# A change to a kernel

A Trainium2 kernel in Tile for eight cores. Each change is traced through the code before it is run; then its result is given, and at the end why.

## The inputs

From the reference program:

~~~python
kernel_name = 'mk_hybrid_d1_jaxref_r8_4687b9'
~~~

The reference program's inputs, by name, type and shape, before any split over the cores:

~~~text
L0_attn_a_inputs: bfloat16 [2, 1024, 512]
L0_attn_a_conv_w: bfloat16 [3, 512, 384]
L0_attn_a_conv_b: bfloat16 [384]
L0_attn_a_wq: bfloat16 [128, 16, 64]
L0_attn_a_bq: bfloat16 [16, 64]
L0_attn_a_wk: bfloat16 [128, 16, 64]
L0_attn_a_bk: bfloat16 [16, 64]
L0_attn_a_wv: bfloat16 [128, 16, 64]
L0_attn_a_bv: bfloat16 [16, 64]
L0_attn_a_wo: bfloat16 [16, 64, 128]
L0_attn_a_bo: bfloat16 [128]
L0_attn_a_proj_w: bfloat16 [128, 512]
L0_attn_a_proj_b: bfloat16 [512]
L0_attn_b_weight_qkv: bfloat16 [6144, 512]
L0_attn_b_weight_proj: bfloat16 [512, 4096]
L0_ffn_gate_w: bfloat16 [16, 512]
L0_ffn_u: bfloat16 [896, 512]
L0_ffn_g: bfloat16 [896, 512]
L0_ffn_d: bfloat16 [512, 896]
~~~

## The kernel

This version passes the check below.

~~~python
import numpy as np
import concourse.bass as bass
import concourse.tile as tile
from concourse import mybir
from concourse.masks import make_identity
BF = mybir.dt.bfloat16
H = mybir.dt.float16
F32 = mybir.dt.float32
U32 = mybir.dt.uint32
ALU = mybir.AluOpType
AF = mybir.ActivationFunctionType
AX = mybir.AxisListType
ET = mybir.EngineType
GROUPS = [list(range(8))]
EPS = 1e-5
NEG = -1e9
def input_shard_spec():
    return {}
class Event:
    def __init__(self):
        self.t = None
def merge(streams, t=0.0):
    st = [dict(g=g, ready=t, wait=None) for g in streams]
    last = {id(s): t for s in st}
    while st:
        for s in st:
            if s["wait"] is not None and s["wait"].t is not None:
                s["ready"] = max(s["ready"], s["wait"].t)
                s["wait"] = None
        live = [s for s in st if s["wait"] is None]
        assert live, "streams wait for each other"
        now = [s for s in live if s["ready"] <= t]
        s = now[0] if now else min(live, key=lambda q: q["ready"])
        t = max(t, s["ready"])
        try:
            y = next(s["g"])
        except StopIteration:
            st.remove(s)
            continue
        if isinstance(y, Event):
            s["wait"] = y
        elif isinstance(y, float):
            s["ready"] = max(s["ready"], y)
        elif y[0] == "set":
            y[1].t = s["ready"] + y[2]
        else:
            t += y[0]
            s["ready"] = t + y[1]
    return t
def cols(n):
    return n / 1.95
def kernel(tc, ins, outs):
    nc = tc.nc
    x_in = ins["L0_attn_a_inputs"]
    out = outs[0]
    edge = np.ones((8, 4, 1), np.float32)
    edge[0, 0:2] = 0.0
    edge[7, 2:4] = 0.0
    edge_t = nc.inline_tensor(edge, name="edge_mask")
    with (
        tc.sbuf_pool(name="wts", bufs=1) as wp_,
        tc.sbuf_pool(name="act", bufs=1) as ap_,
        tc.sbuf_pool(name="rot", bufs=2) as rp,
        tc.sbuf_pool(name="rot1", bufs=1) as r1,
        tc.psum_pool(name="ps", bufs=8) as pp,
        tc.sbuf_pool(name="sh", bufs=1) as sh,
    ):
        class Region:
            def __init__(self, at=0):
                self.at = at
            def tile(self, shape, dt, name):
                t = sh.tile(shape, dt, name=name, offset=self.at)
                n = int(np.prod(shape[1:])) * mybir.dt.size(dt)
                self.at += (n + 31) // 32 * 32
                return t
        aa, ab = Region(), Region()
        def bank(dt=F32, n=512):
            return pp.tile([128, n], dt, name="bank", tag="bank")
        cw = aa.tile([128, 12, 384], BF, name="cw")
        cwv = ins["L0_attn_a_conv_w"][:, :, :].rearrange("k (c p) f -> p (k c) f", p=128)
        def load_cw(eng, k):
            eng.dma_start(out=cw[:, 4 * k : 4 * k + 4, :], in_=cwv[:, 4 * k : 4 * k + 4, :])
        load_cw(nc.scalar, 1)
        pid = nc.sync.partition_id()
        xb = wp_.tile([128, 2, 512], BF, name="xb")
        for n in range(2):
            nc.sync.dma_start(out=xb[:, n, :], in_=x_in[n, bass.ds(pid * 128, 128), :])
        xh = wp_.tile([4, 512], BF, name="xh")
        lft = (pid * 128 + 1023) % 1024
        rgt = (pid * 128 + 128) % 1024
        nc.sync.dma_start(out=xh[0:2, :], in_=x_in[:, bass.ds(lft, 1), :].rearrange("n p f -> (n p) f"))
        nc.sync.dma_start(out=xh[2:4, :], in_=x_in[:, bass.ds(rgt, 1), :].rearrange("n p f -> (n p) f"))
        msk = wp_.tile([4, 1], F32, name="msk")
        nc.sync.dma_start(out=msk[:], in_=edge_t[bass.ds(pid, 1), :, :].rearrange("a p f -> (a p) f"))
        load_cw(nc.sync, 0)
        load_cw(nc.sync, 2)
        bst = wp_.tile([20, 128], BF, name="bst")
        nc.scalar.dma_start(out=bst[0:3, :], in_=ins["L0_attn_a_conv_b"][:].rearrange("(c p) -> c p", p=128))
        for i, nm in enumerate(("bq", "bv")):
            nc.scalar.dma_start(
                out=bst[3 + 8 * i : 11 + 8 * i, :],
                in_=ins["L0_attn_a_" + nm][:, :].rearrange("(c a) e -> c (a e)", a=2),
            )
        nc.scalar.dma_start(out=bst[19:20, :], in_=ins["L0_attn_a_bo"][:].unsqueeze(0))
        wqkv_a = []
        for nm in ("wq", "wk", "wv"):
            t = aa.tile([128, 1024], BF, name=nm)
            nc.sync.dma_start(out=t[:], in_=ins["L0_attn_a_" + nm][:, :, :].rearrange("d h e -> d (h e)"))
            wqkv_a.append(t)
        wq, wk, wv = wqkv_a
        wo = aa.tile([128, 8, 128], BF, name="wo")
        nc.sync.dma_start(
            out=wo[:], in_=ins["L0_attn_a_wo"][:, :, :].rearrange("(c a) e d -> (a e) c d", a=2)
        )
        pw = wp_.tile([128, 512], BF, name="pw")
        nc.sync.dma_start(out=pw[:], in_=ins["L0_attn_a_proj_w"][:, :])
        pb = wp_.tile([128, 512], BF, name="pb")
        nc.sync.dma_start(out=pb[:], in_=ins["L0_attn_a_proj_b"][:].unsqueeze(0).to_broadcast([128, 512]))
        gate = wp_.tile([128, 4, 16], BF, name="gate")
        nc.sync.dma_start_transpose(gate[:], ins["L0_ffn_gate_w"][:, :])
        gw = wp_.tile([128, 4, 896], BF, name="gw")
        uw = wp_.tile([128, 4, 896], BF, name="uw")
        dw = wp_.tile([128, 7, 512], BF, name="dw")
        nc.sync.dma_start_transpose(gw[:], ins["L0_ffn_g"][:, :])
        nc.sync.dma_start_transpose(uw[:], ins["L0_ffn_u"][:, :])
        nc.sync.dma_start_transpose(dw[:], ins["L0_ffn_d"][:, :])
        qkvT, wpT = [], []
        for g in range(8):
            t = wp_.tile([128, 4, 768], BF, name=f"qkvT{g}")
            nc.sync.dma_start_transpose(t[:], ins["L0_attn_b_weight_qkv"][g * 768 : (g + 1) * 768, :])
            qkvT.append(t)
        for g in range(8):
            t = wp_.tile([128, 4, 512], BF, name=f"wpT{g}")
            nc.sync.dma_start_transpose(t[:], ins["L0_attn_b_weight_proj"][:, g * 512 : (g + 1) * 512])
            wpT.append(t)
        ones = wp_.tile([128, 512], BF, name="ones")
        nc.vector.memset(ones[:], 1.0)
        mhalf = wp_.tile([128, 4], F32, name="mhalf")
        nc.vector.memset(mhalf[:], -0.5)
        mv0 = wp_.tile([128, 3, 2], F32, name="mv0")
        nc.vector.memset(mv0[:], 1.0)
        kz = aa.tile([128, 8, 2, 256], H, name="kz")
        nc.vector.memset(kz[0:64, :, 1, :], 0.0)
        nc.vector.memset(kz[64:128, :, 0, :], 0.0)
        ident = wp_.tile([128, 128], BF, name="ident")
        make_identity(nc, ident[:])
        idh = wp_.tile([128, 128], H, name="idh")
        nc.gpsimd.tensor_copy(idh[:], ident[:])
        cm = wp_.tile([128, 128], BF, name="cm")
        nc.gpsimd.memset(cm[:], 0.0)
        nc.gpsimd.affine_select(cm[:], cm[:], pattern=[[-1, 128]], base=0, channel_multiplier=1,
                                compare_op=ALU.is_ge, fill=NEG)
        vaug = aa.tile([128, 2, 16, 65], H, name="vaug")
        nc.gpsimd.memset(vaug[:, :, :, 64:65], 1.0)
        warm = wp_.tile([128, 1], F32, name="warm")
        nc.scalar.activation(warm[:], mhalf[:, 0:1], AF.Exp)
        def norm(xt, dst, P=128, mask=None):
            st = rp.tile([128, 6], F32, name="st")
            mv = rp.tile([128, 2], F32, name="mv")
            ve = rp.tile([128, 1], F32, name="ve")
            rs = rp.tile([128, 1], F32, name="rs")
            nc.vector.bn_stats(st[:P], xt)
            nc.vector.bn_aggr(mv[:P], st[:P])
            nc.vector.tensor_scalar_add(ve[:P], mv[:P, 1:2], EPS)
            nc.gpsimd.tensor_tensor(rs[:P], ve[:P], mhalf[:P, 0:1], op=ALU.pow)
            if mask is not None:
                nc.vector.tensor_mul(rs[:P], rs[:P], mask)
            nc.vector.tensor_scalar(dst, xt, mv[:P, 0:1], rs[:P], ALU.subtract, ALU.mult)
        def xpose(xn, dstT):
            pt = bank(H, 1024)
            for h in range(4):
                nc.tensor.transpose(pt[:, h * 128 : (h + 1) * 128], xn[:, h * 128 : (h + 1) * 128], idh[:])
            nc.scalar.copy(dstT, pt[:, 0:512].rearrange("p (c t) -> p c t", c=4))
        LN_LAT = 3300.0
        def norm_T(xt, dstT, tag):
            xn = rp.tile([128, 512], H, name="xn" + tag)
            norm(xt, xn[:])
            yield 0.0, LN_LAT
            xpose(xn, dstT)
            yield cols(512), 800.0
        order = tc.manual_schedule(engines={ET.PE})
        order.__enter__()
        pwarm = bank()
        for i in range(10):
            nc.tensor.matmul(pwarm[:], ones[:, 0:128], ones[:], start=True, stop=True)
        xnT = aa.tile([128, 4, 2, 130], H, name="xnT")
        xhn = aa.tile([4, 512], H, name="xhn")
        xn0 = [rp.tile([128, 512], H, name=f"xn{n}") for n in range(2)]
        rs0 = wp_.tile([128, 3], F32, name="rs0")
        ve0 = wp_.tile([128, 3], F32, name="ve0")
        def stats0(i, xt, P=128):
            st = wp_.tile([128, 6], F32, name=f"st0_{i}")
            nc.vector.bn_stats(st[:P], xt)
            nc.vector.bn_aggr(mv0[:P, i, :], st[:P])
        def rstd0(sl, n):
            nc.vector.tensor_scalar_add(ve0[:, sl], mv0[:, sl, 1], EPS)
            nc.gpsimd.tensor_tensor(rs0[:, sl], ve0[:, sl], mhalf[:, 0:n], op=ALU.pow)
        stats0(0, xb[:, 0, :])
        rstd0(slice(0, 1), 1)
        stats0(1, xb[:, 1, :])
        stats0(2, xh[:], P=4)
        rstd0(slice(1, 3), 2)
        nc.vector.tensor_scalar(xn0[0][:], xb[:, 0, :], mv0[:, 0, 0:1], rs0[:, 0:1], ALU.subtract, ALU.mult)
        xpose(xn0[0], xnT[:, :, 0, 1:129])
        nc.vector.tensor_scalar(xn0[1][:], xb[:, 1, :], mv0[:, 1, 0:1], rs0[:, 1:2], ALU.subtract, ALU.mult)
        xpose(xn0[1], xnT[:, :, 1, 1:129])
        nc.vector.tensor_mul(rs0[0:4, 2:3], rs0[0:4, 2:3], msk[:])
        nc.vector.tensor_scalar(xhn[:], xh[:], mv0[0:4, 2, 0:1], rs0[0:4, 2:3], ALU.subtract, ALU.mult)
        pth = bank(H, 1024)
        for h in range(4):
            nc.tensor.transpose(pth[:, h * 4 : h * 4 + 4], xhn[:, h * 128 : (h + 1) * 128], idh[0:4, 0:4])
        pthv = pth[:, 0:16].rearrange("p (c s n) -> p c s n", c=4, s=2)
        nc.vector.tensor_copy(xnT[:, :, :, 0], pthv[:, :, 0, :])
        nc.vector.tensor_copy(xnT[:, :, :, 129], pthv[:, :, 1, :])
        pbt = bank(BF, 1024)
        nc.tensor.transpose(pbt[:, 0:20], bst[:, :], ident[0:20, 0:20])
        bT = wp_.tile([128, 20], F32, name="bT")
        nc.vector.tensor_copy(bT[:], pbt[:, 0:20])
        bTb = wp_.tile([128, 8], H, name="bTb")
        nc.vector.tensor_copy(bTb[:], pbt[:, 11:19])
        bq8 = wp_.tile([128, 8], F32, name="bq8")
        nc.vector.tensor_scalar_mul(bq8[:], bT[:, 3:11], 0.125)
        xc = aa.tile([128, 3, 256], H, name="xc")
        pcs = [bank() for _ in range(3)]
        for k in (1, 0, 2):
            for c in range(3):
                for h in range(4):
                    nc.tensor.matmul(
                        pcs[c][:, 0:256].rearrange("p (n t) -> p n t", n=2),
                        cw[:, 4 * k + h, c * 128 : (c + 1) * 128],
                        xnT[:, h, :, k : k + 128],
                        start=(k == 1 and h == 0), stop=(k == 2 and h == 3),
                    )
        for c in range(3):
            nc.scalar.activation(xc[:, c, :], pcs[c][:, 0:256], AF.Identity, bias=bT[:, c : c + 1])
        bo2 = wp_.tile([128, 1], F32, name="bo2")
        xres = [aa.tile([128, 512], F32, name=f"xres{n}") for n in range(2)]
        wpad = [ap_.tile([128, 128], H, name=f"wpad{n}") for n in range(2)]
        exq = wp_.tile([128, 896], BF, name="exq")
        qT = aa.tile([128, 8, 256], H, name="qT")
        ev_qk = [Event() for _ in range(4)]
        ev_v = [Event() for _ in range(2)]
        def s_qkv():
            def v(n):
                for hh in range(2):
                    pv = bank()
                    nc.tensor.matmul(pv[:], xc[:, 2, n * 128 : (n + 1) * 128], wv[:, hh * 512 : (hh + 1) * 512],
                                     start=True, stop=True)
                    nc.vector.tensor_copy(vaug[:, n, hh * 8 : hh * 8 + 8, 0:64],
                                          pv[:].rearrange("p (h e) -> p h e", e=64))
                yield cols(1024), 0.0
                yield "set", ev_v[n], 1500.0
            for cc in range(4):
                pq, pk = bank(), bank()
                for j in range(2):
                    c = 2 * cc + j
                    nc.tensor.matmul(pq[:, j * 256 : (j + 1) * 256], wq[:, c * 128 : (c + 1) * 128], xc[:, 0, :],
                                     start=True, stop=True)
                for j in range(2):
                    c = 2 * cc + j
                    nc.tensor.matmul(pk[:, j * 256 : (j + 1) * 256], wk[:, c * 128 : (c + 1) * 128], xc[:, 1, :],
                                     start=True, stop=True)
                for j in range(2):
                    c = 2 * cc + j
                    nc.scalar.activation(qT[:, c, :], pq[:, j * 256 : (j + 1) * 256], AF.Identity,
                                         bias=bq8[:, c : c + 1], scale=0.125)
                kv = pk[:].rearrange("p (a t) -> p a t", a=2)
                nc.vector.tensor_copy(kz[0:64, 2 * cc : 2 * cc + 2, 0, :], kv[0:64])
                nc.scalar.copy(kz[64:128, 2 * cc : 2 * cc + 2, 1, :], kv[64:128])
                yield cols(1024), 250.0
                yield "set", ev_qk[cc], 1200.0
                if cc == 1:
                    yield from v(1)
            yield from v(0)
            pbo = bank()
            for c in range(8):
                nc.tensor.matmul(pbo[:, 0:1], wo[:, c, :], bTb[:, c : c + 1], start=(c == 0), stop=(c == 7))
            nc.vector.tensor_add(bo2[:], pbo[:, 0:1], bT[:, 19:20])
            yield 250.0, 0.0
            for n in (1, 0):
                nc.gpsimd.tensor_add(xres[n][:], xb[:, n, :], pb[:])
            for n in range(2):
                nc.gpsimd.memset(wpad[n][:], 0.0)
            nc.gpsimd.memset(exq[:], 1.0)
            nc.gpsimd.affine_select(exq[:], exq[:], pattern=[[1, 896]], base=0, channel_multiplier=-56,
                                    compare_op=ALU.is_ge, fill=0.0)
            nc.gpsimd.affine_select(exq[:], exq[:], pattern=[[-1, 896]], base=55, channel_multiplier=56,
                                    compare_op=ALU.is_ge, fill=0.0)
        x1 = [ap_.tile([128, 512], F32, name=f"x1_{n}") for n in range(2)]
        x2 = [ap_.tile([128, 512], F32, name=f"x2_{n}") for n in range(2)]
        x3 = [ap_.tile([128, 512], F32, name=f"x3_{n}") for n in range(2)]
        osb = [aa.tile([128, 1024], H, name=f"osb{n}") for n in range(2)]
        oT = [aa.tile([128, 8, 128], H, name=f"oT{n}") for n in range(2)]
        units = [(n, g) for n in (1, 0) for g in range(4)]
        ev_s = {u: Event() for u in units}
        ev_t = {u: Event() for u in units}
        ev_o = {u: Event() for u in units}
        pr = [aa.tile([128, 4, 128], H, name=f"pr{i}") for i in range(3)]
        pT = [aa.tile([128, 4, 128], H, name=f"pT{i}") for i in range(3)]
        PACE = 1150.0
        def s_score():
            for i, (n, gq) in enumerate(units):
                tok = slice(n * 128, n * 128 + 128)
                yield ev_qk[gq]
                s = bank()
                sv = s[:].rearrange("p (a b) -> p a b", a=4)
                nc.tensor.matmul(sv, ident[:], cm[:].unsqueeze(1).to_broadcast([128, 4, 128]), start=True, stop=False)
                for j in range(2):
                    c = 2 * gq + j
                    nc.tensor.matmul(s[:, j * 256 : (j + 1) * 256].rearrange("p (a b) -> p a b", a=2),
                                     qT[:, c, tok], kz[:, c, :, tok], start=False, stop=(j == 1))
                mn = rp.tile([128, 4], F32, name="mn")
                nc.vector.tensor_reduce(out=mn[:], in_=sv, axis=AX.X, op=ALU.max, negate=True)
                for j in range(4):
                    nc.scalar.activation(pr[i % 3][:, j, :], sv[:, j, :], AF.Exp, bias=mn[:, j : j + 1])
                yield cols(1024), PACE - cols(1024)
                yield "set", ev_s[n, gq], 1000.0
        def s_ptrans():
            for i, u in enumerate(units):
                yield ev_s[u]
                pt = bank(H, 1024)
                for j in range(4):
                    nc.tensor.transpose(pt[:, j * 128 : (j + 1) * 128], pr[i % 3][:, j, :], idh[:])
                ptv = pt[:, 0:512].rearrange("p (a t) -> p a t", a=4)
                nc.scalar.copy(pT[i % 3][:], ptv)
                yield cols(512), 0.0
                yield "set", ev_t[u], 900.0
        def s_pv():
            for i, (n, gq) in enumerate(units):
                yield ev_t[n, gq]
                yield ev_v[n]
                o = bank()
                for j in range(4):
                    nc.tensor.matmul(o[:, j * 65 : j * 65 + 65], pT[i % 3][:, j, :], vaug[:, n, 4 * gq + j, :],
                                     start=True, stop=True)
                ov = o[:, 0:260].rearrange("p (a e) -> p a e", e=65)
                rc = rp.tile([128, 4, 1], F32, name="rc")
                nc.vector.reciprocal(rc[:], ov[:, :, 64:65])
                nc.vector.tensor_tensor(osb[n][:, gq * 256 : (gq + 1) * 256].rearrange("p (a e) -> p a e", e=64),
                                        ov[:, :, 0:64], rc[:].to_broadcast([128, 4, 64]), op=ALU.mult)
                yield cols(260), 0.0
                yield "set", ev_o[n, gq], 800.0
        def s_out(n):
            for half in range(2):
                yield ev_o[n, 2 * half + 1]
                pt = bank(H, 1024)
                for c in range(4):
                    cc = 4 * half + c
                    nc.tensor.transpose(pt[:, c * 128 : (c + 1) * 128], osb[n][:, cc * 128 : (cc + 1) * 128], idh[:])
                nc.scalar.copy(oT[n][:, 4 * half : 4 * half + 4, :],
                               pt[:, 0:512].rearrange("p (c t) -> p c t", c=4))
                yield cols(512), (0.0 if half == 0 else 900.0)
            po = bank()
            for c in range(8):
                nc.tensor.matmul(po[:, 0:128], wo[:, c, :], oT[n][:, c, :], start=(c == 0), stop=(c == 7))
            oT2 = rp.tile([128, 128], H, name="oT2")
            nc.vector.tensor_scalar_add(oT2[:], po[:, 0:128], bo2[:])
            yield cols(1024), 500.0
            py = bank()
            nc.tensor.matmul(py[:], oT2[:], pw[:], start=True, stop=True)
            nc.vector.tensor_add(x1[n][:], py[:], xres[n][:])
            yield cols(512), 800.0
        CH = ((0, 4), (4, 7))
        xTs = [None, None]
        def s_lnT(n, xt):
            xTs[n] = r1.tile([128, 4, 128], H, name="xT" + str(n))
            yield from norm_T(xt, xTs[n][:], str(n))
        def s_ffn(n, xt, dst):
            xT = xTs[n]
            pl = bank()
            for h in range(4):
                nc.tensor.matmul(pl[:, 0:16], xT[:, h, :], gate[:, h, :], start=(h == 0), stop=(h == 3))
            m8 = rp.tile([128, 8], F32, name="m8")
            nc.vector.max(m8[:], pl[:, 0:16])
            dl = rp.tile([128, 1], F32, name="dl")
            nc.vector.tensor_sub(dl[:], m8[:, 0:1], m8[:, 1:2])
            th = rp.tile([128, 1], F32, name="th")
            nc.scalar.activation(th[:], dl[:], AF.Tanh, scale=0.5)
            w2 = rp.tile([128, 1], F32, name="w2")
            nc.vector.tensor_scalar(w2[:], th[:], -0.5, 0.5, ALU.mult, ALU.add)
            wa = rp.tile([128, 16], F32, name="wa")
            nc.vector.tensor_scalar(wa[:], pl[:, 0:16], m8[:, 1:2], w2[:], ALU.is_ge, ALU.mult)
            wb = rp.tile([128, 16], F32, name="wb")
            nc.vector.tensor_scalar(wb[:], pl[:, 0:16], m8[:, 0:1], th[:], ALU.is_ge, ALU.mult)
            nc.vector.tensor_add(wpad[n][:, 0:16], wa[:], wb[:])
            yield 100.0, 0.0
            hh = r1.tile([128, 7, 128], H, name="hh" + str(n))
            hus = []
            for i, (lo, hi) in enumerate(CH):
                w = (hi - lo) * 128
                pg, pu = bank(), bank()
                for c in range(lo, hi):
                    o = slice((c - lo) * 128, (c - lo + 1) * 128)
                    for h in range(4):
                        nc.tensor.matmul(pg[:, o], gw[:, h, c * 128 : (c + 1) * 128], xT[:, h, :],
                                         start=(h == 0), stop=(h == 3))
                sg = rp.tile([128, 512], H, name="sg")
                nc.scalar.activation(sg[:, 0:w], pg[:, 0:w], AF.Silu)
                yield cols(4 * w), 0.0
                for c in range(lo, hi):
                    o = slice((c - lo) * 128, (c - lo + 1) * 128)
                    for h in range(4):
                        nc.tensor.matmul(pu[:, o], uw[:, h, c * 128 : (c + 1) * 128], xT[:, h, :],
                                         start=(h == 0), stop=(h == 3))
                hu = rp.tile([128, 512], H, name="hu")
                nc.vector.tensor_mul(hu[:, 0:w], sg[:, 0:w], pu[:, 0:w])
                hus.append(hu)
                yield cols(4 * w), 0.0
                if i == 0:
                    pwT = bank(H, 1024)
                    nc.tensor.transpose(pwT[:, 0:128], wpad[n][:], idh[:])
                    wT = rp.tile([128, 128], H, name="wT")
                    nc.scalar.copy(wT[:], pwT[:, 0:128])
                    yield cols(128), 0.0
            for i, (lo, hi) in enumerate(CH):
                w = (hi - lo) * 128
                pe = bank()
                for c in range(lo, hi):
                    o = slice((c - lo) * 128, (c - lo + 1) * 128)
                    nc.tensor.matmul(pe[:, o], exq[:, c * 128 : (c + 1) * 128], wT[:], start=True, stop=True)
                nc.vector.tensor_mul(hh[:, lo:hi, :].rearrange("p c t -> p (c t)"), hus[i][:, 0:w], pe[:, 0:w])
                yield cols(w), (0.0 if i == 0 else 500.0)
            py = bank()
            for c in range(4):
                nc.tensor.matmul(py[:], hh[:, c, :], dw[:, c, :], start=(c == 0), stop=False)
            yield cols(2048), 0.0
            for c in range(4, 7):
                nc.tensor.matmul(py[:], hh[:, c, :], dw[:, c, :], start=False, stop=(c == 6))
            nc.vector.tensor_add(dst, py[:], xt)
            yield cols(1536), 900.0
        yT = ab.tile([128, 4, 2, 128], H, name="yT")
        xd = ab.tile([128, 4, 128], H, name="xd")
        v0 = ab.tile([128, 8, 128], H, name="v0")
        v1 = ab.tile([128, 8, 128], H, name="v1")
        kd = ab.tile([128, 8, 128], H, name="kd")
        vs = ab.tile([128, 8, 128], H, name="vs")
        vd = ab.tile([128, 8, 128], H, name="vd")
        wps = ab.tile([128, 8, 512], H, name="wps")
        tv = ab.tile([128, 32, 128], H, name="tv")
        every = [ab.tile([128, 8, 512], BF, name=f"every{n}") for n in range(2)]
        qs = [ab.tile([128, 4, 128], H, name=f"qs{i}") for i in range(4)]
        mine = [ap_.tile([128, 512], BF, name=f"mine{n}") for n in range(2)]
        sc = 0.5 / float(np.sqrt(128.0))
        ev_yA, ev_yB, ev_xd = Event(), Event(), Event()
        ev_f2 = Event()
        ev_tv = [Event() for _ in range(8)]
        ev_w = [Event() for _ in range(8)]
        ev_kd = [Event() for _ in range(2)]
        ev_v0 = [Event() for _ in range(2)]
        ev_v1 = [Event() for _ in range(2)]
        def proj4(dst, lo, rhs, off):
            p = bank()
            for g in range(lo, lo + 4):
                o = slice((g - lo) * 128, (g - lo + 1) * 128)
                for h in range(4):
                    nc.tensor.matmul(p[:, o], qkvT[g][:, h, off : off + 128], rhs(h), start=(h == 0), stop=(h == 3))
            nc.scalar.copy(dst[:, lo : lo + 4, :], p[:].rearrange("p (g t) -> p g t", g=4))
        def gather(n):
            with tc.collective(replica_groups=GROUPS, shared_outs=[every[n][:]], sems=1) as cc:
                (recv,) = cc.sems
                cc.remote_dma_broadcast_einops(every[n][:], mine[n][:], remote_sem=recv, repeat="R p f -> S p R f")
                cc.wait_inc(recv, 16, acquire=[every[n][:]])
            nc.sync.dma_start(out=out[n, :, :].rearrange("(r p) f -> p r f", p=128), in_=every[n][:])
        def s_a1():
            yield from s_out(0)
            yield from s_lnT(0, x1[0][:])
            yield from s_ffn(0, x1[0][:], x2[0][:])
            yield from norm_T(x2[0][:], yT[:, :, 0, :], "0")
            yield "set", ev_yA, 0.0
            for i, lo in enumerate((0, 4)):
                proj4(v0, lo, lambda h: yT[:, h, 0, :], 640)
                yield cols(2048), 0.0
                yield "set", ev_v0[i], 900.0
            pa = bank()
            for g in range(8):
                yield ev_w[g]
                nc.tensor.matmul(pa[:], v0[:, g, :], wps[:, g, :], start=(g == 0), stop=(g == 7))
                yield cols(512), 0.0
            nc.vector.tensor_add(x3[0][:], pa[:], x2[0][:])
            yield 0.0, 900.0
            yield from s_lnT(0, x3[0][:])
            yield "set", ev_f2, 0.0
        def s_a2():
            yield ev_f2
            yield from s_ffn(0, x3[0][:], mine[0][:])
            gather(0)
        def s_b():
            yield from s_out(1)
            yield from s_lnT(1, x1[1][:])
            yield from s_ffn(1, x1[1][:], x2[1][:])
            yield from norm_T(x2[1][:], yT[:, :, 1, :], "1")
            yield "set", ev_yB, 0.0
            def q(g):
                p = bank()
                for j in range(4):
                    for h in range(4):
                        nc.tensor.matmul(p[:, j * 128 : (j + 1) * 128], qkvT[g][:, h, j * 128 : (j + 1) * 128],
                                         yT[:, h, 1, :], start=(h == 0), stop=(h == 3))
                nc.scalar.copy(qs[g % 4][:], p[:].rearrange("p (a t) -> p a t", a=4))
            prs = [None] * 8
            def prod(g):
                prs[g] = rp.tile([128, 4, 128], H, name="prd")
                nc.vector.tensor_tensor(prs[g][:], qs[g % 4][:],
                                        kd[:, g, :].unsqueeze(1).to_broadcast([128, 4, 128]), op=ALU.mult)
            def scale(g):
                pd = bank()
                nc.tensor.matmul(pd[:], ones[:, 0:128], prs[g][:].rearrange("p a t -> p (a t)"), start=True, stop=True)
                tt = rp.tile([128, 4, 128], H, name="tt")
                nc.scalar.activation(tt[:], pd[:].rearrange("p (a t) -> p a t", a=4), AF.Tanh, scale=sc)
                nc.vector.tensor_tensor(tv[:, 4 * g : 4 * g + 4, :], tt[:],
                                        vd[:, g, :].unsqueeze(1).to_broadcast([128, 4, 128]), op=ALU.mult)
            for g in range(3):
                q(g)
                yield cols(2048), 0.0
            yield ev_kd[0]
            prod(0)
            for g in range(8):
                if 3 <= g + 2 < 8 and g >= 1:
                    q(g + 2)
                    yield cols(2048), 0.0
                if g + 1 < 8:
                    yield ev_kd[(g + 1) // 4]
                    prod(g + 1)
                yield ev_v0[g // 4]
                yield ev_v1[g // 4]
                scale(g)
                yield cols(512), 0.0
                yield "set", ev_tv[g], 1800.0
        def s_v1():
            yield ev_yB
            for i, lo in enumerate((0, 4)):
                proj4(v1, lo, lambda h: yT[:, h, 1, :], 640)
                yield cols(2048), 0.0
                yield ev_v0[i]
                gs = slice(lo, lo + 4)
                nc.vector.tensor_sub(vd[:, gs, :], v0[:, gs, :], v1[:, gs, :])
                nc.vector.tensor_add(vs[:, gs, :], v0[:, gs, :], v1[:, gs, :])
                yield "set", ev_v1[i], 1000.0
        def s_kd():
            yield ev_yB
            yield ev_yA
            nc.vector.tensor_sub(xd[:], yT[:, :, 0, :], yT[:, :, 1, :])
            yield 0.0, 600.0
            for i, lo in enumerate((0, 4)):
                proj4(kd, lo, lambda h: xd[:, h, :], 512)
                yield cols(2048), 0.0
                yield "set", ev_kd[i], 800.0
        def s_presum():
            for g in range(8):
                yield 46500.0 + 1900.0 * g
                hs = rp.tile([128, 2, 512], H, name="hs")
                nc.vector.tensor_add(hs[:], wpT[g][:, 0:2, :], wpT[g][:, 2:4, :])
                nc.vector.tensor_add(wps[:, g, :], hs[:, 0, :], hs[:, 1, :])
                yield "set", ev_w[g], 2000.0
        def s_p():
            yield ev_tv[0]
            pb_ = bank()
            for g in range(8):
                yield ev_tv[g]
                for j in range(4):
                    nc.tensor.matmul(pb_[:], tv[:, 4 * g + j, :], wpT[g][:, j, :],
                                     start=(g == 0 and j == 0), stop=False)
                yield cols(2048), 0.0
            for g in range(8):
                yield ev_w[g]
                nc.tensor.matmul(pb_[:], vs[:, g, :], wps[:, g, :], start=False, stop=(g == 7))
                yield cols(512), 0.0
            nc.vector.scalar_tensor_tensor(out=x3[1][:], in0=pb_[:], scalar=0.5, in1=x2[1][:],
                                           op0=ALU.mult, op1=ALU.add)
            yield 0.0, 900.0
            yield from s_lnT(1, x3[1][:])
            yield from s_ffn(1, x3[1][:], mine[1][:])
            gather(1)
        merge([s_pv(), s_ptrans(), s_score(), s_qkv(), s_kd(), s_b(), s_a1(), s_v1(), s_p(), s_a2(), s_presum()],
              t=14000.0)
        order.__exit__(None, None, None)
~~~

## The check

Each version is built for the chip and then run in the instruction-level simulator with its race detector on. The run must end, and the outputs must be finite and agree with the reference within bounds. A version can fail by a data race, a semaphore race, a deadlock, NaN or inf, wrong values, a read of memory that it has not written, or a refusal by the build. The simulator fills memory that was never written with NaN and refuses most reads of bytes that still belong to an earlier tile. Tile gives a tile its slot at its first write; tiles of one tag take their slots in the order in which the code first writes them, while other ready work may be reordered; a deadlock over slots is found when the kernel is built.

## Change 1, to the kernel above

~~~diff
--- before.py
+++ after.py
@@ -139,9 +139,7 @@
         nc.vector.memset(mhalf[:], -0.5)
         mv0 = wp_.tile([128, 3, 2], F32, name="mv0")
         nc.vector.memset(mv0[:], 1.0)
-        kz = aa.tile([128, 8, 2, 256], H, name="kz")
-        nc.vector.memset(kz[0:64, :, 1, :], 0.0)
-        nc.vector.memset(kz[64:128, :, 0, :], 0.0)
+        kT = aa.tile([128, 8, 256], H, name="kT")
         ident = wp_.tile([128, 128], BF, name="ident")
         make_identity(nc, ident[:])
         idh = wp_.tile([128, 128], H, name="idh")
@@ -265,8 +263,7 @@
                     nc.scalar.activation(qT[:, c, :], pq[:, j * 256 : (j + 1) * 256], AF.Identity,
                                          bias=bq8[:, c : c + 1], scale=0.125)
                 kv = pk[:].rearrange("p (a t) -> p a t", a=2)
-                nc.vector.tensor_copy(kz[0:64, 2 * cc : 2 * cc + 2, 0, :], kv[0:64])
-                nc.scalar.copy(kz[64:128, 2 * cc : 2 * cc + 2, 1, :], kv[64:128])
+                nc.scalar.copy(kT[:, 2 * cc : 2 * cc + 2, :], kv)
                 yield cols(1024), 250.0
                 yield "set", ev_qk[cc], 1200.0
                 if cc == 1:
@@ -293,11 +290,12 @@
         oT = [aa.tile([128, 8, 128], H, name=f"oT{n}") for n in range(2)]
         units = [(n, g) for n in (1, 0) for g in range(4)]
         ev_s = {u: Event() for u in units}
+        ev_e = {u: Event() for u in units}
         ev_t = {u: Event() for u in units}
         ev_o = {u: Event() for u in units}
         pr = [aa.tile([128, 4, 128], H, name=f"pr{i}") for i in range(3)]
         pT = [aa.tile([128, 4, 128], H, name=f"pT{i}") for i in range(3)]
-        PACE = 1150.0
+        PACE = 1350.0
         def s_score():
             for i, (n, gq) in enumerate(units):
                 tok = slice(n * 128, n * 128 + 128)
@@ -305,16 +303,15 @@
                 s = bank()
                 sv = s[:].rearrange("p (a b) -> p a b", a=4)
                 nc.tensor.matmul(sv, ident[:], cm[:].unsqueeze(1).to_broadcast([128, 4, 128]), start=True, stop=False)
-                for j in range(2):
-                    c = 2 * gq + j
-                    nc.tensor.matmul(s[:, j * 256 : (j + 1) * 256].rearrange("p (a b) -> p a b", a=2),
-                                     qT[:, c, tok], kz[:, c, :, tok], start=False, stop=(j == 1))
+                for j in range(4):
+                    c, r = 2 * gq + j // 2, slice(64 * (j % 2), 64 * (j % 2) + 64)
+                    nc.tensor.matmul(sv[:, j, :], qT[r, c, tok], kT[r, c, tok], start=False, stop=(j == 3))
                 mn = rp.tile([128, 4], F32, name="mn")
                 nc.vector.tensor_reduce(out=mn[:], in_=sv, axis=AX.X, op=ALU.max, negate=True)
                 for j in range(4):
                     nc.scalar.activation(pr[i % 3][:, j, :], sv[:, j, :], AF.Exp, bias=mn[:, j : j + 1])
                 yield cols(1024), PACE - cols(1024)
-                yield "set", ev_s[n, gq], 1000.0
+                yield "set", ev_s[n, gq], 1100.0
         def s_ptrans():
             for i, u in enumerate(units):
                 yield ev_s[u]
@@ -322,7 +319,10 @@
                 for j in range(4):
                     nc.tensor.transpose(pt[:, j * 128 : (j + 1) * 128], pr[i % 3][:, j, :], idh[:])
                 ptv = pt[:, 0:512].rearrange("p (a t) -> p a t", a=4)
-                nc.scalar.copy(pT[i % 3][:], ptv)
+                if i % 3 == 2:
+                    nc.scalar.copy(pT[i % 3][:], ptv)
+                else:
+                    nc.vector.tensor_copy(pT[i % 3][:], ptv)
                 yield cols(512), 0.0
                 yield "set", ev_t[u], 900.0
         def s_pv():
@@ -385,41 +385,40 @@
             nc.vector.tensor_add(wpad[n][:, 0:16], wa[:], wb[:])
             yield 100.0, 0.0
             hh = r1.tile([128, 7, 128], H, name="hh" + str(n))
-            hus = []
-            for i, (lo, hi) in enumerate(CH):
-                w = (hi - lo) * 128
-                pg, pu = bank(), bank()
+            def up(p, wt, lo, hi):
                 for c in range(lo, hi):
                     o = slice((c - lo) * 128, (c - lo + 1) * 128)
                     for h in range(4):
-                        nc.tensor.matmul(pg[:, o], gw[:, h, c * 128 : (c + 1) * 128], xT[:, h, :],
+                        nc.tensor.matmul(p[:, o], wt[:, h, c * 128 : (c + 1) * 128], xT[:, h, :],
                                          start=(h == 0), stop=(h == 3))
+            sgs = []
+            for lo, hi in CH:
+                w = (hi - lo) * 128
+                pg = bank()
+                up(pg, gw, lo, hi)
                 sg = rp.tile([128, 512], H, name="sg")
                 nc.scalar.activation(sg[:, 0:w], pg[:, 0:w], AF.Silu)
+                sgs.append(sg)
                 yield cols(4 * w), 0.0
-                for c in range(lo, hi):
-                    o = slice((c - lo) * 128, (c - lo + 1) * 128)
-                    for h in range(4):
-                        nc.tensor.matmul(pu[:, o], uw[:, h, c * 128 : (c + 1) * 128], xT[:, h, :],
-                                         start=(h == 0), stop=(h == 3))
-                hu = rp.tile([128, 512], H, name="hu")
-                nc.vector.tensor_mul(hu[:, 0:w], sg[:, 0:w], pu[:, 0:w])
-                hus.append(hu)
-                yield cols(4 * w), 0.0
-                if i == 0:
-                    pwT = bank(H, 1024)
-                    nc.tensor.transpose(pwT[:, 0:128], wpad[n][:], idh[:])
-                    wT = rp.tile([128, 128], H, name="wT")
-                    nc.scalar.copy(wT[:], pwT[:, 0:128])
-                    yield cols(128), 0.0
+            pwT = bank(H, 1024)
+            nc.tensor.transpose(pwT[:, 0:128], wpad[n][:], idh[:])
+            wT = rp.tile([128, 128], H, name="wT")
+            nc.scalar.copy(wT[:], pwT[:, 0:128])
+            yield cols(128), 0.0
+            sws = []
             for i, (lo, hi) in enumerate(CH):
                 w = (hi - lo) * 128
+                pu = bank()
+                up(pu, uw, lo, hi)
                 pe = bank()
                 for c in range(lo, hi):
                     o = slice((c - lo) * 128, (c - lo + 1) * 128)
                     nc.tensor.matmul(pe[:, o], exq[:, c * 128 : (c + 1) * 128], wT[:], start=True, stop=True)
-                nc.vector.tensor_mul(hh[:, lo:hi, :].rearrange("p c t -> p (c t)"), hus[i][:, 0:w], pe[:, 0:w])
-                yield cols(w), (0.0 if i == 0 else 500.0)
+                sw = rp.tile([128, 512], H, name="sw")
+                nc.vector.tensor_mul(sw[:, 0:w], sgs[i][:, 0:w], pe[:, 0:w])
+                nc.vector.tensor_mul(hh[:, lo:hi, :].rearrange("p c t -> p (c t)"), sw[:, 0:w], pu[:, 0:w])
+                yield cols(5 * w), 0.0
+            yield 0.0, 300.0
             py = bank()
             for c in range(4):
                 nc.tensor.matmul(py[:], hh[:, c, :], dw[:, c, :], start=(c == 0), stop=False)
@@ -490,6 +489,8 @@
             yield from s_ffn(1, x1[1][:], x2[1][:])
             yield from norm_T(x2[1][:], yT[:, :, 1, :], "1")
             yield "set", ev_yB, 0.0
+        def s_q():
+            yield ev_yB
             def q(g):
                 p = bank()
                 for j in range(4):
@@ -547,11 +548,16 @@
                 yield "set", ev_kd[i], 800.0
         def s_presum():
             for g in range(8):
-                yield 46500.0 + 1900.0 * g
+                yield 49000.0 + 2070.0 * g
                 hs = rp.tile([128, 2, 512], H, name="hs")
-                nc.vector.tensor_add(hs[:], wpT[g][:, 0:2, :], wpT[g][:, 2:4, :])
-                nc.vector.tensor_add(wps[:, g, :], hs[:, 0, :], hs[:, 1, :])
-                yield "set", ev_w[g], 2000.0
+                if g < 5:
+                    for j in range(2):
+                        nc.gpsimd.tensor_add(hs[:, j, :], wpT[g][:, 2 * j, :], wpT[g][:, 2 * j + 1, :])
+                    nc.gpsimd.tensor_add(wps[:, g, :], hs[:, 0, :], hs[:, 1, :])
+                else:
+                    nc.vector.tensor_add(hs[:], wpT[g][:, 0:2, :], wpT[g][:, 2:4, :])
+                    nc.vector.tensor_add(wps[:, g, :], hs[:, 0, :], hs[:, 1, :])
+                yield "set", ev_w[g], 5000.0
         def s_p():
             yield ev_tv[0]
             pb_ = bank()
@@ -571,6 +577,6 @@
             yield from s_lnT(1, x3[1][:])
             yield from s_ffn(1, x3[1][:], mine[1][:])
             gather(1)
-        merge([s_pv(), s_ptrans(), s_score(), s_qkv(), s_kd(), s_b(), s_a1(), s_v1(), s_p(), s_a2(), s_presum()],
+        merge([s_pv(), s_ptrans(), s_score(), s_qkv(), s_kd(), s_b(), s_a1(), s_q(), s_v1(), s_p(), s_a2(), s_presum()],
               t=14000.0)
         order.__exit__(None, None, None)
~~~

### Trace

1. The diff, hunk by hunk.
   - a) `kz` (128x8x2x256 H, 8192 B per partition) and its two memsets go; `kT` (128x8x256 H, 4096 B) takes its place in region `aa`. Later `aa` tiles move down 4096 B.
   - b) `s_qkv`: two half-partition copies into `kz` become one ACT copy into `kT`.
   - c) `ev_e` is added; `PACE` is 1350.
   - d) `s_score`: two K=128 matmuls of N=256 become four of K=64, N=128, on partitions 0:64 or 64:128, all into bank tile `s`.
   - e) `s_ptrans`: the evacuation goes to DVE for `i % 3` of 0 and 1.
   - f) `s_ffn`: both gate chunks first, then the transpose, then up chunks; tag `hu` goes and tag `sw` comes.
   - g) `s_b` is cut after `ev_yB`; the rest is a new stream `s_q`.
   - h) `s_presum`: five of eight groups move to Pool, with new times.
   - i) `merge` takes `s_q()` after `s_a1()`.

2. Who writes `kT` before its reads? `nc.scalar.copy(kT[:, 2 * cc : 2 * cc + 2, :], kv)` with `cc` 0..3 covers chunks 0..7, all 128 partitions and 256 columns. `kv` is `pk` viewed as p, 2, 256. `s_score` reads chunk `2 * gq + j // 2`, so gq=0 reads 0 and 1, and gq=3 reads 6 and 7. `yield ev_qk[gq]` places the reads after the copies. No `kz` name remains. Every byte read is written.

3. Do the moved offsets break the overlay of `aa` by `ab`? With `kT`: `cw` ends at 9216, wq/wk/wv at 15360, `wo` at 17408, `kT` at 21504, `vaug` at 25664, `xnT` at 27744, `xhn` at 28768, `xc` at 30304, `xres` at 34400, `qT` at 38496, `osb` at 42592, `oT` at 46688, `pr` at 49760, `pT` at 52832. In `ab`: `wps` occupies 13312..21504 (over wv, `wo`, `kT`), `tv` runs to 29696, `every0` to 37888, `every1` to 46080, `qs` to 50176. The region shrinks from 56928 to 52832 B. One early writer is `s_presum` into `wps`, over `wo`. Its first trip is at 49000, while the last read of `wo`, in `s_out(0)`, follows eight units paced 1350 from a start near 14000, around the thirties of microseconds. `tv` needs the final products, after both FFNs, so `vaug` is finished by then. No aliased old tile is read after its successor's emission.

4. The score matmuls. Per unit, bank tile `s` (one 2 KiB bank, all four quadrants) receives:
   - the mask: `ident[:]`, K=128, `start=True`, all 512 columns;
   - j=0: `r` = 0:64, columns 0..127;
   - j=1: `r` = 64:128, columns 128..255;
   - j=2: `r` = 0:64, next chunk, columns 256..383;
   - j=3: `r` = 64:128, columns 384..511, `stop=True`.

   Numerically this is sound: the mask matmul sets every column's bit, each later one has `start=False` and adds once, and head 2c+(j%2) meets its own 64 rows. Both operands start at the same partition, 0 or 64, a legal row position.

5. Can j=0 and j=1 be in the array together? Their row groups are disjoint: rows 0-63 and rows 64-127. The Trainium skill's TensorE page states that LDWEIGHTS is pulled ahead of in-flight matmuls when row groups do not conflict, and that matmuls on different row tiles then run concurrently, about 4 ns apart in start. In-order start and end do not separate the streams: each has N=128 columns, about 53 ns warm, so a 4 ns offset leaves nearly total overlap. Both write all 128 output partitions of one bank.

6. Is that permitted? The Trainium skill's PSUM page says different row tiles cannot access the same bank at the same time, that software must synchronise them, and that two TensorE writes from different row tiles of one tiling mode into one bank x quadrant raise a collision at 4 or more fp32 columns. Disjoint columns do not help, since the unit is bank x quadrant. Here it is 128 columns in all four quadrants.

7. Does anything order j=0 before j=1? No instruction sits between them except weight loads. `order = tc.manual_schedule(engines={ET.PE})` fixes only PE issue order. Tile gives two TensorE instructions queue order only, which is not enough across row tiles of one bank; without a wait or an explicit drain between them, each row tile would need its own PSUM tile, and `s` is shared. The pairs j=0/1, j=1/2 and j=2/3 each alternate row halves, in each of 8 units. The mask matmul covers all rows, so it conflicts with j=0's row group and is not part of the hazard.

8. Does the passing code have this already? There, scores contract all 128 partitions against zero-padded `kz`; the K=4 transposes into `pth` all use rows 0..3, and `pbt` has one transpose. The alternation of row halves in one bank is new with this change, and it follows from removing the zero halves.

9. `s_ptrans` on DVE reads one PSUM tensor (H) and writes SBUF. `pT[i % 3]` is rewritten only after the earlier unit's PV matmuls, a tracked dependency. Legal.

10. `s_ffn` slots. `sg` has two slots, both held by one FFN until its `sw` products. If the two FFNs interleave (A0, B0, A1 of `sg`), A1's Silu waits for A0's release, which needs A's `pwT`, `pu` and `pe`. Meanwhile held banks are about pg A1, pg B1, pwT, pu and pe, under 8, and the `wT` copy has another tag, so it can be scheduled first. No cycle is found. `sw * pu` and `sg * pe` each have one PSUM input. `hh` chunks 0..3 and 4..6 are all written before `dw`.

11. `s_q`: it waits `ev_yB`, then `ev_kd`, `ev_v0`, `ev_v1`; their setters `s_kd`, `s_a1`, `s_v1` do not wait on `ev_tv`, so merge has no cycle. q(4) rewrites `qs[0]` after prod(0) at g=2; at the last trip only scale(7) remains. `prd` has at most two live tiles.

12. `s_presum`: Pool adds take SBUF operands only; (w0+w1)+(w2+w3) is the same sum up to fp16 rounding. `hs` rotates over two slots in order g=0..7, so DVE's g=5 waits for Pool's g=3. `ev_w[g]` precedes each `wps` read. Closed.

13. Weighing. Names, extents, slots and sums hold. One fault remains, met first in unit (1,0): `nc.tensor.matmul(sv[:, j, :], qT[r, c, tok], kT[r, c, tok], ...)` alternates row tiles into a single bank with nothing between them. It recurs in every unit and on every schedule, since PE order is fixed. The expected report is a PSUM bank conflict between two TensorE writes; a checker that assumed serial matmuls would be the only way past it.

Verdict before the run: it fails with a data race (chance of passing: 20 in 100).

### Result

The version failed with a data race.

~~~text
concourse.bass_interp.WorkerRaceCondition: Worker process crashed during simulation: 1 (exit code 1), 2 (exit code 1), 3 (exit code 1), 4 (exit code 1), 5 (exit code 1), 6 (exit code 1), 7 (exit code 1), 8 (exit code 1)
Worker 1 raised bass_rust.PsumBankConflict: PSUM bank conflict (core 0): PE WRITE(bank_376) and the earlier PE WRITE(bank_376) both use PSUM bank 2, partitions 0-31, and nothing orders them: the earlier instruction is PE instruction #142 and engine PE is only synchronized with PE instructions through #126. PSUM collision: two Tensor Engine matmuls from different row tiles (stationary operands at SBUF partitions 0 and 64, tiling mode 64x128) write the same PSUM bank quadrant (partitions 0-127 and 0-127) without ordering. The PE array runs different row tiles of one tiling mode concurrently; on  [cut]
Prior Instruction I-378 :  PE Matmult wait:S[Activation_88]>=9 out=[dt.float32@bank_376_set:[[512, 128], [1, 128]]] in=[dt.float16@kT_189_set+128:[[2048, 64], [1, 128]], dt.float16@qT_318_set+128:[[2048, 64], [1, 128]]] start_tensor_calc=False stop_tensor_calc=False tile_size=(64, 128) tile_position=(0, 0) ldweights=False  layer=timed_kernel
Current Instruction I-379 :  PE Matmult out=[dt.float32@bank_376_set+128:[[512, 128], [1, 128]]] in=[dt.float16@kT_189_set+131200:[[2048, 64], [1, 128]], dt.float16@qT_318_set+131200:[[2048, 64], [1, 128]]] start_tensor_calc=False stop_tensor_calc=False tile_size=(64, 128) tile_position=(64, 0) ldweights=False  layer=timed_kernel
Prior Instruction Traceback:
File "kernel.py", line 580, in kernel
merge([s_pv(), s_ptrans(), s_score(), s_qkv(), s_kd(), s_b(), s_a1(), s_q(), s_v1(), s_p(), s_a2(), s_presum()],
File "kernel.py", line 36, in merge
y = next(s["g"])
File "kernel.py", line 308, in s_score
nc.tensor.matmu
~~~

## Trying a fix

Steps 4 to 7 found it: I-378 is j=0 at tile_position (0, 0), I-379 is j=1 at (64, 0), unit (1,0), both into bank_376. Even and odd heads need separate banks, each with its own mask, so K=64 stays.

~~~diff
--- before.py
+++ after.py
@@ -301,14 +301,18 @@
                 tok = slice(n * 128, n * 128 + 128)
                 yield ev_qk[gq]
-                s = bank()
-                sv = s[:].rearrange("p (a b) -> p a b", a=4)
-                nc.tensor.matmul(sv, ident[:], cm[:].unsqueeze(1).to_broadcast([128, 4, 128]), start=True, stop=False)
+                sp = [bank() for _ in range(2)]
+                sv = [s[:, 0:256].rearrange("p (a b) -> p a b", a=2) for s in sp]
+                for b in range(2):
+                    nc.tensor.matmul(sv[b], ident[:], cm[:].unsqueeze(1).to_broadcast([128, 2, 128]),
+                                     start=True, stop=False)
                 for j in range(4):
                     c, r = 2 * gq + j // 2, slice(64 * (j % 2), 64 * (j % 2) + 64)
-                    nc.tensor.matmul(sv[:, j, :], qT[r, c, tok], kT[r, c, tok], start=False, stop=(j == 3))
+                    nc.tensor.matmul(sv[j % 2][:, j // 2, :], qT[r, c, tok], kT[r, c, tok], start=False, stop=(j >= 2))
                 mn = rp.tile([128, 4], F32, name="mn")
-                nc.vector.tensor_reduce(out=mn[:], in_=sv, axis=AX.X, op=ALU.max, negate=True)
+                for b in range(2):
+                    nc.vector.tensor_reduce(out=mn[:, 2 * b : 2 * b + 2], in_=sv[b], axis=AX.X, op=ALU.max, negate=True)
                 for j in range(4):
-                    nc.scalar.activation(pr[i % 3][:, j, :], sv[:, j, :], AF.Exp, bias=mn[:, j : j + 1])
+                    m = 2 * (j % 2) + j // 2
+                    nc.scalar.activation(pr[i % 3][:, j, :], sv[j % 2][:, j // 2, :], AF.Exp, bias=mn[:, m : m + 1])
                 yield cols(1024), PACE - cols(1024)
                 yield "set", ev_s[n, gq], 1100.0
~~~

Each score bank now sees the full-height mask and then two products of one row tile, so no pair of row tiles meets in a bank. The head to column map of mn is 0, 2, 1, 3 and is followed by the bias. A unit takes two of the eight banks, both freed by readers that need no later matmul. The remaining risk is a slot cycle in s_ffn or an overlay fault that the first failure hid. Chance of passing: 82 in 100.

The patched version passed the check.

The run confirms that the build and the race detector accept the split, with values in bounds; the patched version was not run on a chip. The patch cures the fault: each score bank now takes its half-height products from one row half. It gives up one bank more per unit, plus a second mask matmul and a second reduction. "Even and odd heads need separate banks" overstates: the need is that no two row halves meet unordered in one bank.

## Why change 1 failed

The deciding rule stands in the message and in the Trainium skill's PSUM page: matmuls from different row tiles of one tiling mode may not write one bank and quadrant at the same time, and queue order does not keep them apart.

Before the change, the zero halves of `kz` let each score matmul contract all 128 partitions, so every write to a score bank came from the same full-height tile.

A chip would be expected to meet the fault too: the PSUM page measures error 1004 for such writes at four or more fp32 columns; this kernel on a chip is not run.

The trace in hindsight. The verdict before the run was right. Steps 5 to 7 decided it, and step 13 named the unit. Step 3's "around the thirties of microseconds" rests on the stream estimates in `merge`, so its overlay claim is a guess; its byte totals recount correctly. Step 10's slot argument was a search without a built schedule. The patched version keeps `kT`, the `sg`/`sw` tags, `s_q` and the Pool pre-sums, and its pass settles those doubts for the build and the simulator only.

To carry over. When a full-height matmul is split into partial-K matmuls at different start partitions, check that no two row tiles of one tiling mode write the same PSUM bank and quadrant with only TensorE queue order between them, even in disjoint columns.
